# A change to a kernel

A Trainium2 kernel in Tile for eight cores. Each change is traced through the code before it is run; then its result is given, and at the end why.

## The inputs

From the reference program:

~~~python
kernel_name = 'mk_hybrid_d1_jaxref_r8_c690c8'
~~~

The reference program's inputs, by name, type and shape, before any split over the cores:

~~~text
L0_attn_a_x: bfloat16 [1, 1024, 256]
L0_attn_a_Wqkv: bfloat16 [256, 768]
L0_attn_a_Wo: bfloat16 [256, 256]
L0_attn_b_W_c: bfloat16 [256, 64]
L0_attn_b_W_cp: bfloat16 [256, 192]
L0_attn_b_W_qc: bfloat16 [192, 2048]
L0_attn_b_W_qr: bfloat16 [192, 1024]
L0_attn_b_W_kc: bfloat16 [64, 2048]
L0_attn_b_W_kr: bfloat16 [256, 64]
L0_attn_b_W_v: bfloat16 [64, 2048]
L0_attn_b_W_o: bfloat16 [2048, 256]
L0_attn_b_W_idx: bfloat16 [256, 1024]
L0_attn_b_W_gate: bfloat16 [256, 8]
L0_attn_b_W_sq: bfloat16 [128, 128]
L0_attn_b_W_sk: bfloat16 [128, 128]
L0_attn_b_W_sv: bfloat16 [128, 128]
L0_attn_b_W_iout: bfloat16 [128, 256]
L0_ffn_w_fc: bfloat16 [1024, 256]
L0_ffn_w_proj: bfloat16 [256, 1024]
~~~

## The kernel

This version passes the check below. Parts that the changes do not touch are left out, as marked.

~~~python
import math
import numpy as np
from concourse import bass, mybir
from concourse.kernels.custom_comms.mesh import tile_mesh_einops_device
A = mybir.AluOpType
F = mybir.ActivationFunctionType
X = mybir.AxisListType.X
bf = mybir.dt.bfloat16
f32 = mybir.dt.float32
CORES = ("core_a", "core_b", "hbm")
GROUPS = [list(range(8))]
NEG = -1.0e30
QB, QEPS = 128.0, 1e-6
def input_shard_spec():
    c = CORES
    return {
        "L0_attn_a_x": (None, c, None),
        "L0_attn_b_W_qc": (None, c),
        "L0_attn_b_W_qr": (None, c),
        "L0_attn_b_W_kc": (None, c),
        "L0_attn_b_W_v": (None, c),
        "L0_attn_b_W_o": (c, None),
# ... lines 23 to 26 left out
def _rope_tables():
    inv = 1.0 / 10000.0 ** (np.arange(0, 64, 2)[:32].astype(np.float32) / 64)
    fr = np.outer(np.arange(1024, dtype=np.float32), inv)
    cos, sin = np.cos(fr).T, np.sin(fr).T
    c2 = np.concatenate([cos, cos], 0)
    s2 = np.concatenate([-sin, sin], 0)
    t = np.concatenate([c2, s2], 1)
    return np.concatenate([t, t], 0).astype(np.float32)
ET = mybir.EngineType
def kernel(tc, ins, outs):
# ... lines 37 to 39 left out
    with ExitStack() as ctx:
        cp = ctx.enter_context(tc.sbuf_pool(name="const", bufs=1))
        wp = ctx.enter_context(tc.sbuf_pool(name="work", bufs=3))
        ps_s = ctx.enter_context(tc.psum_pool(name="ps_s", bufs=2))
        ps_t = ctx.enter_context(tc.psum_pool(name="ps_t", bufs=3))
# ... lines 45 to 48 left out
        P = lambda n: ins["L0_attn_b_" + n][:, :]
        def sb(name, shape, dt=bf):
            return cp.tile(shape, dt, name=name)
        def wt(name, shape, dt=bf, tag=None):
            return wp.tile(shape, dt, name=name, tag=tag or name)
        def mbank(name, shape, dt=f32):
            return ps_t.tile(shape, dt, name=name, tag="t")
        def vcopy(o, i):
            nc.vector.tensor_copy(out=o, in_=i)
        def acopy(o, i, scale=1.0):
            nc.scalar.activation(out=o, in_=i, func=F.Copy, scale=scale)
        def mm(o, l, r, start, stop):
            nc.tensor.matmul(o, lhsT=l, rhs=r, start=start, stop=stop)
        x0 = sb("x0", [128, 256])
# ... lines 63 to 75 left out
        nc.scalar.dma_start(out=wff[:, 1, :].rearrange("p (t o) -> p t o", t=2),
                            in_=ins["L0_ffn_w_proj"].rearrange("(t p) o -> p t o", p=128))
        def load(name, shape, src):
            t = sb(name, shape)
            nc.sync.dma_start(out=t[:], in_=src)
            return t
# ... lines 82 to 92 left out
        wg = load("wg", [128, 2, 8], P("W_gate").rearrange("(k p) c -> p k c", p=128))
# ... lines 94 to 97 left out
        rt = sb("rt", [128, 2, 1024], f32)
# ... lines 99 to 104 left out
        own_d = nc.inline_tensor(np.tile(np.arange(64, dtype=np.float32), (8, 1)), name="ownid")
# ... lines 106 to 112 left out
        onesf = sb("onesf", [128, 128], f32)
# ... lines 114 to 118 left out
        nc.vector.memset(sgn[:, 2:4], -1.0)
        onesb = sb("onesb", [128, 128])
        nc.vector.memset(onesb[:], 1.0)
        wqp = sb("wqp", [128, 2, 2, 4, 32])
        nc.vector.memset(wqp[:], 0.0)
# ... lines 124 to 127 left out
        mrow = sb("mrow", [128, 1024])
        nc.gpsimd.memset(mrow[:], 0.0)
        nc.gpsimd.affine_select(out=mrow[:, 896:1024], in_=mrow[:, 896:1024], pattern=[[-1, 128]],
                                compare_op=A.is_ge, fill=NEG, base=0, channel_multiplier=1)
        qz = [sb("qz0", [128, 1024]), sb("qz1", [128, 1024])]
        for t in qz:
            nc.gpsimd.memset(t[:], 0.0)
        kTa = sb("kTa", [128, 1024])
        nc.vector.memset(kTa[64:128, :], 0.0)
        nc.vector.memset(kTa[64:65, :], 1.0)
        idb = sb("idb", [128, 128])
        vcopy(idb[:], idf[:])
        def tbank(name, shape, dt=f32):
            return ps_t.tile(shape, dt, name=name, tag="t")
        def warm(n, bank=tbank):
            t = bank("warm", [128, 512])
            for _ in range(n):
                mm(t[:], zero[:, 0:128], zero[:], True, True)
        warm(9)
        def meanvar(x_ap, nm):
            st = wt(nm + "s", [128, 6], f32, "bns")
            nc.vector.bn_stats(out=st[:], in_=x_ap)
            mv = wt(nm + "mv", [128, 2], f32, "mv")
            nc.vector.bn_aggr(out=mv[:], in_=st[:])
            return mv
        def rsqrt(v_ap, eps, nm, c=1.0):
            t = wt(nm + "e", [128, 1], f32, "rse")
            nc.vector.tensor_scalar(out=t[:], in0=v_ap, scalar1=c, scalar2=eps, op0=A.mult, op1=A.add)
            r = wt(nm + "r", [128, 1], f32, "rsr")
            nc.gpsimd.tensor_tensor(out=r[:], in0=t[:], in1=mhalf[:], op=A.pow)
            return r
        def transposes(pt, src, n):
            for j in range(n):
                nc.tensor.transpose(pt[:, j, :], in_=src(j), identity=idb[:])
        def gather(dst, src, pat, stream=None):
            tile_mesh_einops_device(tc, dst, src, repeat=pat, replica_groups=GROUPS, stream=stream)
        mv = meanvar(x0[:], "ln0")
# ... lines 165 to 167 left out
        pt = mbank("ptx", [128, 2, 128], bf)
# ... lines 169 to 178 left out
        gsall = sb("gsall", [128, 8, 2], f32)
        gather(gsall[:], gsum[:], "R p k -> S p R k", "b")
        for j in range(2):
            nc.vector.tensor_scalar_mul(
                out=wqp[:, :, j, 0:2, 0:16],
                in0=wq[:, :, j, :].rearrange("p k (h c) -> p k h c", h=2), scalar1=0.25 if j == 0 else 1.0)
        gam = sb("gam", [128, 3, 2], f32)
        gfc, gpj = gam[:, 0, 0:1], gam[:, 0, 1:2]
        tlo = sb("tlo", [128, 2, 256]); thi = sb("thi", [128, 2, 256])
        wpk = sb("wpk", [128, 512])
        wall = sb("wall", [128, 8, 512])
        fills = []
        held = []
        def filler(pe=None, post=None):
            fills.append((pe, post))
        def step():
            while held:
                held.pop()()
            if fills:
                pe, post = fills.pop(0)
                if pe:
                    pe()
                if post:
                    held.append(post)
        hold = {}
        def g_pe():
            gst = wt("gst", [128, 2], f32)
            nc.vector.reduce_sum(out=gst[:], in_=gsall[:].rearrange("p r k -> p k r"), axis=X)
            hold["g"] = mbank("pg", [128, 2])
            mm(hold["g"][:], onesf[:], gst[:], True, True)
        def g_post():
            nc.vector.tensor_scalar_mul(out=gam[:, 0, :], in0=hold["g"][:], scalar1=1.0 / 262144)
            nc.vector.tensor_scalar(out=gam[:, 1, :], in0=gam[:, 0, :], scalar1=1e-6, scalar2=0.5, op0=A.add, op1=A.mult)
            nc.vector.tensor_scalar(out=gam[:, 2, :], in0=gam[:, 0, :], scalar1=1e-6, scalar2=-0.5, op0=A.add, op1=A.mult)
            for j in range(2):
                nc.gpsimd.tensor_scalar(out=thi[:, j, :], in0=wff[:, j, :], scalar1=gam[:, 1, j:j + 1], scalar2=None, op0=A.is_gt)
                nc.gpsimd.tensor_scalar(out=tlo[:, j, :], in0=wff[:, j, :], scalar1=gam[:, 2, j:j + 1], scalar2=None, op0=A.is_lt)
            nc.gpsimd.tensor_tensor(out=thi[:], in0=thi[:], in1=tlo[:], op=A.subtract)
        def t_pe():
            hold["t"] = mbank("ptw", [128, 4, 128], bf)
            transposes(hold["t"], lambda j: thi[:, j // 2, (j % 2) * 128:(j % 2) * 128 + 128], 4)
        def t_post():
            acopy(wpk[:], hold["t"][:].rearrange("p a b -> p (a b)"))
            gather(wall[:], wpk[:], "R p c -> S p R c", "b")
        sc = 1.0 / math.sqrt(192.0)
        wqT = sb("wqT", [128, 2, 320])
        R0 = sb("R0", [128, 384]); R1 = sb("R1", [64, 384])
        wcpT0 = sb("wcpT0", [128, 2, 128]); wcpT1 = sb("wcpT1", [64, 2, 128])
        wqa = sb("wqa", [128, 2, 384])
        wka = sb("wka", [128, 2, 4, 64])
        wcd = sb("wcd", [128, 2, 2, 64])
        wvo = sb("wvo", [128, 256])
        wvoall = sb("wvoall", [128, 8, 256])
        def ropecols(a, b, src, nh):
            s = src.rearrange("p (h d two) -> p h two d", h=nh, two=2)
            nc.gpsimd.tensor_copy(out=a.rearrange("p (h two d) -> p h two d", h=nh, two=2), in_=s)
            b = b.rearrange("p (h two d) -> p h two d", h=nh, two=2)
            nc.gpsimd.tensor_copy(out=b[:, :, 0, :], in_=s[:, :, 1, :])
            nc.gpsimd.tensor_copy(out=b[:, :, 1, :], in_=s[:, :, 0, :])
        def f_pool():
            ropecols(R0[:, 128:256], R0[:, 256:384], wqr0[:], 2)
            ropecols(R1[:, 128:256], R1[:, 256:384], wqr1[:], 2)
            for k in range(2):
                ropecols(wka[:, k, 0, :], wka[:, k, 2, :], wkr[:, k, :], 1)
            nc.gpsimd.tensor_copy(out=wka[:, :, 1, :], in_=wka[:, :, 0, :])
            nc.gpsimd.tensor_copy(out=wka[:, :, 3, :], in_=wka[:, :, 2, :])
            for d in range(2):
                nc.gpsimd.tensor_copy(out=wcd[:, :, d, :], in_=wc[:])
            nc.gpsimd.tensor_copy(out=widxf[:], in_=widx[:])
            nc.gpsimd.tensor_tensor(out=wof[:], in0=wo[:, 0, :], in1=wo[:, 1, :], op=A.add)
        def f_wqT():
            pt = hold["wqT"] = tbank("pwt", [128, 2, 320], bf)
            for h in range(2):
                hs = slice(h * 128, h * 128 + 128)
                nc.tensor.transpose(pt[:, h, 0:128], in_=wqc0[:, hs], identity=idb[:])
                nc.tensor.transpose(pt[:, h, 128:192], in_=wqc1[:, hs], identity=idb[0:64, 0:64])
                nc.tensor.transpose(pt[:, h, 192:256], in_=wkc[:, hs], identity=idb[0:64, 0:64])
                nc.tensor.transpose(pt[:, h, 256:320], in_=wv[:, hs], identity=idb[0:64, 0:64])
        def f_R():
            pr = hold["R"] = tbank("pr", [128, 256])
            for h in range(2):
                o = (1 - h) * 64
                mm(pr[:, o:o + 64], wqT[:, h, 0:128], wqT[:, h, 192:256], True, True)
                mm(pr[0:64, 128 + o:192 + o], wqT[:, h, 128:192], wqT[:, h, 192:256], True, True)
        def f_R_post():
            acopy(R0[:, 0:128], hold["R"][:, 0:128])
            acopy(R1[:, 0:128], hold["R"][0:64, 128:256])
        def f_cpT():
            pt = hold["cp"] = tbank("pcp", [128, 2, 2, 128], bf)
            for k in range(2):
                nc.tensor.transpose(pt[:, 0, k, :], in_=wcp[:, k, 0:128], identity=idb[:])
                nc.tensor.transpose(pt[0:64, 1, k, :], in_=wcp[:, k, 128:192], identity=idb[:])
        def f_cpT_post():
            acopy(wcpT0[:], hold["cp"][:, 0])
            acopy(wcpT1[:], hold["cp"][0:64, 1])
        def f_wqa(k):
            pr = hold["qa"] = mbank("pr2", [128, 384])
            mm(pr[:], wcpT0[:, k, :], R0[:], True, False)
            mm(pr[:], wcpT1[:, k, :], R1[:], False, True)
        def f_wvo():
            pr = hold["vo"] = mbank("pr3", [128, 256])
            for h in range(2):
                mm(pr[h * 64:h * 64 + 64, :], wqT[:, h, 256:320], wo[:, h, :], True, True)
        wsT = sb("wsT", [128, 3, 128])
        BT = sb("BT", [128, 128], f32)
        GT = sb("GT", [128, 128], f32)
        GW = sb("GW", [128, 256], f32)
        widxf = sb("widxf", [128, 2, 128], f32)
        wof = sb("wof", [128, 256], f32)
        def f_sp0():
            hold["s0"] = mbank("psw", [128, 3, 128], bf)
            transposes(hold["s0"], lambda j: wsm[:, j, :], 3)
        def f_sp1():
            pr = hold["s1"] = mbank("psb", [128, 256])
            mm(pr[:, 0:128], wsT[:, 1, :], wsT[:, 0, :], True, True)
            mm(pr[:, 128:256], wsm[:, 3, :], wsT[:, 2, :], True, True)
        def f_sp1_post():
            acopy(BT[:], hold["s1"][:, 0:128], 1.0 / math.sqrt(128.0))
            acopy(GT[:], hold["s1"][:, 128:256], 0.125)
        def f_sp2():
            hold["s2"] = mbank("psg", [128, 256])
            mm(hold["s2"][:], GT[:], wof[:], True, True)
        def attention(order, qn, kn, kblk, dv, vaug, orow, post, mode, augq=None):
            units = [(t, h) for t in order for h in range(2)]
            n = len(units)
            S, SM, NM, PR, PT, PS = {}, {}, {}, {}, {}, {}
            po = {}
            def e_s(i):
                t, h = units[i]
                S[i] = ps_s.tile([128, 1024], f32, name="s", tag="s")
                nk = (t + 1) * 128
                for c in range(0, nk, 512):
                    w = min(512, nk - c)
                    mm(S[i][:, c:c + w], qn(t, h), kn(h, c // 512, w), True, True)
            def e_max(i):
                t, h = units[i]
                nk = (t + 1) * 128
                if mode(t, h) == "T":
                    SM[i] = wt("smb", [128, 1024], bf)
                    NM[i] = wt("nmb", [128, 1], bf)
                else:
                    SM[i] = wt("sm", [128, 1024], f32)
                    NM[i] = wt("nm", [128, 1], f32)
                nc.vector.tensor_tensor_reduce(out=SM[i][:, 0:nk], in0=S.pop(i)[:, 0:nk], in1=mrow[:, 1024 - nk:],
                                               scale=-1.0, scalar=-NEG, op0=A.add, op1=A.min, accum_out=NM[i][:])
            def e_aug(i):
                t, h = units[i]
                if augq is None or t < 4:
                    return
                pa = mbank("pa", [1, 128])
                mm(pa[:], NM[i][:], idb[:], True, True)
                acopy(augq(t, h), pa[:])
            def e_st(i, b):
                t, h = units[i]
                if mode(t, h) != "T" or b > t:
                    return
                w = min(4, t + 1 - b)
                p = ps_t.tile([128, 4, 128], f32, name="st", tag="t")
                aug = augq is not None and t >= 4
                if not aug:
                    nc.tensor.matmul(p[:, 0:w, :], lhsT=NM[i][:].to_broadcast([128, 128]),
                                     rhs=idb[:].unsqueeze(1).to_broadcast([128, w, 128]), start=True, stop=False,
                                     skip_group_check=True)
                for kb in range(b, b + w):
                    nc.tensor.matmul(p[:, kb - b, :], lhsT=kblk(kb, h), rhs=qn(t, h), start=aug and kb == b,
                                     stop=(kb == b + w - 1 and kb != t), skip_group_check=True)
                if b + w == t + 1:
                    nc.tensor.matmul(p[:, t - b, :], lhsT=mrow[:, 896:1024], rhs=idb[:], start=False, stop=True,
                                     skip_group_check=True)
                PT.setdefault(i, []).append(p)
            def e_exp(i):
                t, h = units[i]
                if mode(t, h) == "T":
                    return
                nk = (t + 1) * 128
                PR[i] = wt("pr_", [128, 1024])
                nc.scalar.activation(out=PR[i][:, 0:nk], in_=SM.pop(i)[:, 0:nk], func=F.Exp, bias=NM.pop(i)[:], scale=-1.0)
            def e_t(i):
                t, h = units[i]
                if mode(t, h) == "T":
                    PS[i] = wt("pT", [128, 8, 128])
                    for b, p in zip(range(0, t + 1, 4), PT.pop(i)):
                        w = min(4, t + 1 - b)
                        nc.scalar.activation(out=PS[i][:, b:b + w, :], in_=p[:, 0:w, :], func=F.Exp)
                    return
                PT[i] = ps_t.tile([128, 8, 128], bf, name="pt", tag="t")
                p = PR.pop(i)
                transposes(PT[i], lambda j: p[:, j * 128:(j + 1) * 128], t + 1)
            def e_ev(i):
                t, h = units[i]
                if mode(t, h) == "T":
                    return
                PS[i] = wt("pT", [128, 8, 128])
                (acopy if mode(t, h) == "A" else vcopy)(PS[i][:, 0:t + 1, :], PT.pop(i)[:, 0:t + 1, :])
            def e_pv(i):
                t, h = units[i]
                if h == 0:
                    po[t] = ps_o.tile([128, 2, dv + 1], f32, name="po", tag="o")
                p = PS.pop(i)
                for kb in range(t + 1):
                    mm(po[t][:, h, :], p[:, kb, :], vaug(kb, h), kb == 0, kb == t)
            def e_norm(i):
                t, h = units[i]
                if h == 0:
                    return
                rc = wt("rc", [128, 2, 1], f32)
                nc.vector.reciprocal(out=rc[:], in_=po[t][:, :, dv:dv + 1])
                nc.vector.tensor_tensor(out=orow(t), in0=po.pop(t)[:, :, 0:dv], in1=rc[:].to_broadcast([128, 2, dv]),
                                        op=A.mult)
                post(t)
            stages = [(e_s, 0), (e_t, 3), (e_ev, 3), (lambda i: e_st(i, 0), 2), (e_exp, 2), (e_pv, 4),
                      (lambda i: e_st(i, 4), 2), (e_max, 1), (e_norm, 5)]
            if augq is not None:
                stages = [(e_s, 0), (e_t, 4), (e_aug, 2), (lambda i: e_st(i, 0), 3), (e_pv, 5),
                          (lambda i: e_st(i, 4), 3), (e_max, 1), (e_norm, 6)]
            for i in range(n + max(lag for _, lag in stages) + 1):
                while augq is not None and held:
                    held.pop()()
                for f, lag in stages:
                    if 0 <= i - lag < n:
                        f(i - lag)
                step()
        def proj(half):
            cs = slice(half * 512, half * 512 + 512)
            p = {}
            for j in (1, 0):
                p[j] = (ps_t if half else ps_s).tile([128, 512], f32, name="pq", tag="t" if half else "s")
                for k in range(2):
                    mm(p[j][:], wqp[:, k, j].rearrange("p a b -> p (a b)"), xTall[:, half * 4:half * 4 + 4, k, :], k == 0, k == 1)
            (acopy if half else vcopy)(kTa[0:64, cs], p[1][0:64, :])
            acopy(qz[0][0:32, cs], p[0][0:32, :])
            (acopy if half else vcopy)(qz[1][32:64, cs], p[0][32:64, :])
        pvh = {}
        def v_half(b):
            def pe():
                pv = pvh[b] = mbank("pv", [128, 4, 32])
                for t in range(4):
                    for k in range(2):
                        mm(pv[:, t, :], xTall[:, b + t, k, :], wq[:, k, 2, :], k == 0, k == 1)
            def post():
                acopy(va[:, b:b + 4, :, 0:16], pvh[b][:].rearrange("p t (h c) -> p t h c", h=2))
            filler(pe, post)
# ... lines 421 to 428 left out
        for _ in range(4):
            filler()
        filler(t_pe, lambda: (t_post(), f_pool()))
        ORDER = [1, 3, 5, 7, 6, 4, 2, 0]
        attention(ORDER,
# ... lines 434 to 436 left out
                  16, lambda kb, h: va[:, kb, h, :],
                  lambda t: oa[:, t, :].rearrange("p (h c) -> p h c", h=2), lambda t: None,
                  lambda t, h: "T", lambda t, h: qz[h][64:65, t * 128:t * 128 + 128])
        while fills or held:
            step()
        f_cpT()
        f_cpT_post()
        f_wqT()
        acopy(wqT[:], hold["wqT"][:])
        warm(3)
        nc.scalar.preload_act_table(F.Gelu)
        sched.close()
        ctx.enter_context(tc.manual_schedule(engines={ET.PE, ET.Activation, ET.DVE, ET.SP}))
        oaall = sb("oaall", [128, 8, 32])
        tile_mesh_einops_device(tc, oaall[:], oa[:], rearrange="R p S c -> S p R c", replica_groups=GROUPS)
        oT = sb("oT", [128, 2, 128])
        oa2 = oaall[:].rearrange("p r c -> p (r c)")
        pt = mbank("pto", [128, 2, 128], bf)
        transposes(pt, lambda j: oa2[:, j * 128:(j + 1) * 128], 2)
        vcopy(oT[:], pt[:])
        px = mbank("px", [128, 256])
        for k in range(2):
            mm(px[:], oT[:, k, :], woa[:, k, :], k == 0, k == 1)
        x1 = sb("x1", [128, 256], f32)
        CL = (QB - QEPS) / QB
        def ffn(px, res, x, dst, nm, before, after):
            ex0 = wt(nm + "ex0", [128, 2], f32, "ex0")
            nc.vector.tensor_tensor_reduce(out=x[:], in0=px, in1=res, scale=1.0, scalar=NEG, op0=A.add, op1=A.max,
                                           accum_out=ex0[:, 0:1])
            st = wt(nm + "s", [128, 6], f32, "bns")
            nc.vector.bn_stats(out=st[:], in_=x[:])
            jk0 = wt(nm + "jk0", [128, 256], bf, "jk0")
            nc.vector.tensor_scalar(out=jk0[:], in0=x[:], scalar1=-1.0, scalar2=None, op0=A.mult, op1=A.max,
                                    accum_out=ex0[:, 1:2])
            mv = wt(nm + "mv", [128, 2], f32, "mv")
            nc.vector.bn_aggr(out=mv[:], in_=st[:])
            sg0 = wt(nm + "sg0", [128, 2], f32, "sg0")
            nc.vector.tensor_scalar(out=sg0[:], in0=sgn[:, 1:3], scalar1=mv[:, 0:1], scalar2=-1.0, op0=A.mult, op1=A.mult)
            r12 = rsqrt(mv[:, 1:2], 1e-11, nm + "1", c=1.0 + 1e-6)
            am = wt(nm + "am", [128, 1], f32, "am")
            nc.vector.tensor_tensor_reduce(out=sg0[:], in0=sg0[:], in1=ex0[:], scale=1.0, scalar=0.0, op0=A.add, op1=A.max,
                                           accum_out=am[:])
            s1 = wt(nm + "s1", [128, 1], f32, "s1")
            nc.gpsimd.tensor_tensor(out=s1[:], in0=r12[:], in1=gfc, op=A.mult)
            nc.gpsimd.tensor_tensor(out=s1[:], in0=s1[:], in1=am[:], op=A.mult)
            qa = wt(nm + "qa", [128, 1], f32, "qa")
            nc.vector.reciprocal(out=qa[:], in_=am[:])
            y = wt(nm + "y", [128, 256], bf, "y")
            nc.vector.tensor_scalar(out=y[:], in0=x[:], scalar1=mv[:, 0:1], scalar2=qa[:], op0=A.subtract, op1=A.mult)
            before()
            def clip(o, i):
                nc.vector.tensor_scalar(out=o, in0=i, scalar1=-CL, scalar2=CL, op0=A.max, op1=A.min)
            pt = mbank("pty", [128, 2, 128], bf)
            transposes(pt, lambda j: y[:, j * 128:(j + 1) * 128], 2)
            yT = wt(nm + "yT", [128, 2, 128], bf, "yT")
            clip(yT[:], pt[:])
            gl = wt(nm + "g", [128, 1024], bf, "gl")
            gs = wt(nm + "gs", [128, 2], f32, "gsum")
            ex = wt(nm + "ex", [128, 4], f32, "ex")
            jk = wt(nm + "jk", [128, 1024], bf, "jk")
            nm2 = wt(nm + "m2", [128, 1], f32, "m2")
            for n in range(2):
                ns = slice(n * 512, n * 512 + 512)
                ph = ps_s.tile([128, 512], f32, name=nm + "h", tag="s")
                for k in range(2):
                    mm(ph[:], yT[:, k, :], wall[:, 4 * n:4 * n + 4, k * 128:k * 128 + 128], k == 0, k == 1)
                nc.scalar.activation(out=gl[:, ns], in_=ph[:], func=F.Gelu, scale=s1[:], accum_out=gs[:, n:n + 1])
                nc.vector.tensor_scalar(out=jk[:, ns], in0=gl[:, ns], scalar1=1.0, scalar2=None, op0=A.mult, op1=A.max,
                                        accum_out=ex[:, n:n + 1])
                if n == 1:
                    nc.vector.tensor_scalar(out=nm2[:], in0=gs[:, 0:1], scalar1=gs[:, 1:2], scalar2=-1.0 / 1024,
                                            op0=A.add, op1=A.mult)
                nc.vector.tensor_scalar(out=jk[:, ns], in0=gl[:, ns], scalar1=-1.0, scalar2=None, op0=A.mult, op1=A.max,
                                        accum_out=ex[:, 2 + n:3 + n])
            sq = wt(nm + "sq", [128, 1], f32, "sq")
# ... lines 512 to 523 left out
            pj = ps_o.tile([128, 256], f32, name=nm + "pj", tag="o")
            pts = []
            for g in range(2):
                nc.vector.tensor_scalar(out=y2[:, g * 512:g * 512 + 512], in0=gl[:, g * 512:g * 512 + 512], scalar1=nm2[:],
                                        scalar2=qa2[:], op0=A.add, op1=A.mult)
                pt = ps_t.tile([128, 4, 128], bf, name=nm + "pt", tag="t")
                transposes(pt, lambda j: y2[:, (4 * g + j) * 128:(4 * g + j + 1) * 128], 4)
                pts.append(pt)
            s2 = wt(nm + "s2", [128, 1], f32, "s2")
            nc.gpsimd.tensor_scalar(out=s2[:], in0=sq[:], scalar1=1.0 / 1024, scalar2=1e-6, op0=A.mult, op1=A.add)
            nc.gpsimd.tensor_tensor(out=s2[:], in0=s2[:], in1=mhalf[:], op=A.pow)
            nc.gpsimd.tensor_tensor(out=s2[:], in0=s2[:], in1=gpj, op=A.mult)
            nc.gpsimd.tensor_tensor(out=s2[:], in0=s2[:], in1=am2[:], op=A.mult)
            for g in range(2):
                clip(y2T[:, 4 * g:4 * g + 4, :], pts[g][:])
                for k in range(4 * g, 4 * g + 4):
                    mm(pj[:], y2T[:, k, :], wall[:, k, 256:512], k == 0, k == 7)
            nc.vector.scalar_tensor_tensor(out=dst[:], in0=pj[:], scalar=s2[:], in1=x[:], op0=A.mult, op1=A.add)
        x2 = sb("x2", [128, 256], f32)
        def before1():
            f_R()
            f_R_post()
            warm(4)
        def after1():
            nc.scalar.preload_act_table(F.Exp)
            warm(7)
        ffn(px[:], x0[:], x1, x2, "f1", before1, after1)
        for h in range(2):
            f_wqa(h)
            acopy(wqa[:, h, :], hold["qa"][:], sc)
        warm(4)
        mv = meanvar(x2[:], "ln3")
        r3 = rsqrt(mv[:, 1:2], 1e-5, "ln3")
        x3h = sb("x3h", [128, 256])
        nc.vector.tensor_scalar(out=x3h[:], in0=x2[:], scalar1=mv[:, 0:1], scalar2=r3[:], op0=A.subtract, op1=A.mult)
        pt = mbank("ptx3", [128, 2, 128], bf)
        transposes(pt, lambda j: x3h[:, j * 128:(j + 1) * 128], 2)
        x3T = sb("x3T", [128, 2, 128])
        vcopy(x3T[:], pt[:])
        x3all = sb("x3all", [128, 8, 2, 128])
        gather(x3all[:], x3T[:], "R p k t -> S p R k t")
        pk = ps_s.tile([128, 512], f32, name="pk", tag="s")
        for j, w in enumerate((wka[:, :, 0:2, :], wka[:, :, 2:4, :], wcd[:])):
            w = w.rearrange("p k d c -> p k (d c)")
            for k in range(2):
                mm(pk[:, j * 128:j * 128 + 128], w[:, k, :], x3T[:, k, :], k == 0, k == 1)
        for k in range(2):
            mm(pk[:, 384:448], x3T[:, k, :], wc[:, k, :], k == 0, k == 1)
        t1 = wt("t1k", [128, 128], f32)
        nc.vector.tensor_tensor(out=t1[:], in0=pk[:, 0:128], in1=rto[:, 0, :], op=A.mult)
        t2 = wt("t2k", [128, 128], f32)
        nc.vector.tensor_tensor(out=t2[:], in0=pk[:, 128:256], in1=rto[:, 1, :], op=A.mult)
        nc.vector.tensor_tensor(out=kpack[0:64, 0:128], in0=t1[0:64, :], in1=t2[0:64, :], op=A.add)
        nc.vector.tensor_tensor(out=kpack[64:128, 128:256], in0=t1[64:128, :], in1=t2[64:128, :], op=A.add)
        acopy(kpack[64:128, 0:128], pk[64:128, 256:384])
        acopy(kpack[0:64, 128:256], pk[0:64, 256:384])
        acopy(kpack[:, 256:320], pk[:, 384:448])
        kall = sb("kall", [128, 8, 322])
        gather(kall[:], kpack[:], "R p f -> S p R f", "b")
        x3f = sb("x3f", [128, 256], f32)
        nc.vector.tensor_scalar(out=x3f[:], in0=x2[:], scalar1=mv[:, 0:1], scalar2=r3[:], op0=A.subtract, op1=A.mult)
        x3l = sb("x3l", [128, 256])
        nc.vector.tensor_tensor(out=x3l[:], in0=x3f[:], in1=x3h[:], op=A.subtract)
        qT = [sb("qT0", [128, 1024]), sb("qT1", [128, 1024])]
        def qproj(half):
            cs = slice(half * 512, half * 512 + 512)
            pp = []
            for j, w in enumerate((wqa[:, :, 128:256], wqa[:, :, 256:384], wqa[:, :, 0:128])):
                p_ = (ps_t if j < 2 else ps_s).tile([128, 512], f32, name="pqk", tag="t" if j < 2 else "s")
                for k in range(2):
                    mm(p_[:], w[:, k, :], x3all[:, half * 4:half * 4 + 4, k, :], k == 0, k == 1)
                pp.append(p_)
            t1 = wt("t1", [128, 512], bf)
            nc.vector.tensor_tensor(out=t1[:], in0=pp[0][:], in1=rt[:, 0, cs], op=A.mult)
            t2 = wt("t2", [128, 512], bf)
            nc.vector.tensor_tensor(out=t2[:], in0=pp[1][:], in1=rt[:, 1, cs], op=A.mult)
            acopy(qT[0][64:128, cs], pp[2][64:128, :])
            acopy(qT[1][0:64, cs], pp[2][0:64, :])
            nc.vector.tensor_tensor(out=qT[0][0:64, cs], in0=t1[0:64, :], in1=t2[0:64, :], op=A.add)
            nc.vector.tensor_tensor(out=qT[1][64:128, cs], in0=t1[64:128, :], in1=t2[64:128, :], op=A.add)
        qproj(0)
        pt = mbank("ptl", [128, 2, 128], bf)
        transposes(pt, lambda j: x3l[:, j * 128:(j + 1) * 128], 2)
        x3lT = sb("x3lT", [128, 2, 128])
        acopy(x3lT[:], pt[:])
        pg = mbank("pgate", [8, 128])
        for i, src in enumerate((x3T, x3lT)):
            for k in range(2):
                mm(pg[:], wg[:, k, :], src[:, k, :], i == 0 and k == 0, i == 1 and k == 1)
        gown = sb("gown", [8, 128], f32)
        acopy(gown[:], pg[:])
        qproj(1)
        topl = sb("topl", [8, 8], f32)
        nc.vector.max(out=topl[:], in_=gown[:])
        cand = sb("cand", [8, 8, 8], f32)
        gather(cand[:], topl[:], "R p t -> S p R t", "b")
        lix = sb("lix", [8, 8], mybir.dt.uint32)
        nc.vector.max_index(out=lix[:], in_max=topl[:], in_values=gown[:])
        cand2 = cand[:].rearrange("p r t -> p (r t)")
        lif = sb("lif", [8, 8], f32)
        top = sb("top", [8, 8], f32)
        tix = sb("tix", [8, 8], mybir.dt.uint32)
        tixf = sb("tixf", [8, 8], f32)
        hit = sb("hit", [8, 8, 8], f32)
        slot = sb("slot", [8, 8], f32)
        dg = sb("dg", [8, 8, 8], f32)
        oh = sb("oh", [128, 64], f32)
        selp = sb("selp", [128, 8, 2, 8], f32)
        selall = sb("selall", [128, 8, 2, 8], f32)
        selx = sb("selx", [128, 2, 8], f32)
        sel = sb("sel", [128, 8], f32)
        su = sb("su", [128, 8], f32)
        smx = sb("smx", [8, 1], f32)
        sp = sb("sp", [8, 8], f32)
        sl = sb("sl", [8, 1], f32)
        zz = sb("zz", [128, 8], f32)
        zs = sb("zs", [128, 1], f32)
        ioc = sb("ioc", [128, 2], f32)
        ioall = sb("ioall", [128, 8, 2], f32)
        iosum = sb("iosum", [128, 2], f32)
        dio = sb("dio", [128, 2, 128])
        def s1():
            nc.vector.max(out=top[:], in_=cand2)
            nc.vector.tensor_scalar_add(out=lif[:], in0=lix[:], scalar1=1.0)
            nc.vector.max_index(out=tix[:], in_max=top[:], in_values=cand2)
        def s2():
            vcopy(tixf[:], tix[:])
            nc.vector.tensor_tensor(out=hit[:], in0=tixf[:].unsqueeze(2).to_broadcast([8, 8, 8]),
                                    in1=own8[:].unsqueeze(1).to_broadcast([8, 8, 8]), op=A.is_equal)
        def s3():
            nc.vector.tensor_tensor(out=hit[:], in0=hit[:], in1=lif[:].unsqueeze(1).to_broadcast([8, 8, 8]), op=A.mult)
            nc.vector.reduce_sum(out=slot[:], in_=hit[:], axis=X)
        def s4():
            nc.vector.tensor_tensor(out=dg[:], in0=slot[:].unsqueeze(1).to_broadcast([8, 8, 8]),
                                    in1=idf[0:8, 0:8].unsqueeze(2).to_broadcast([8, 8, 8]), op=A.mult)
        def s5():
            hold["x"] = mbank("pix", [128, 64])
            mm(hold["x"][:], onesf[0:8, :], dg[:].rearrange("p a b -> p (a b)"), True, True)
        def s5p():
            nc.vector.tensor_scalar(out=oh[:], in0=hold["x"][:], scalar1=tok[:], scalar2=None, op0=A.is_equal)
        def s6():
            hold["l"] = mbank("psl", [128, 128])
            for k in range(2):
                mm(hold["l"][:, k * 64:k * 64 + 64], x3f[:, k * 128:k * 128 + 128], oh[:], True, True)
        def s6p():
            acopy(selp[:].rearrange("p s k i -> p k s i"), hold["l"][:].rearrange("p (k s i) -> p k s i", k=2, s=8))
            tile_mesh_einops_device(tc, selall[:], selp[:], rearrange="R p S k i -> S p R k i", replica_groups=GROUPS,
                                    stream="b")
        def s7():
            nc.vector.reduce_sum(out=selx[:], in_=selall[:].rearrange("p r k i -> p k i r"), axis=X)
        def s8():
            hold["i"] = mbank("pi", [128, 8])
            for k in range(2):
                mm(hold["i"][:], widxf[:, k, :], selx[:, k, :], k == 0, k == 1)
        def s9():
            hold["u"] = mbank("pu", [128, 8])
            mm(hold["u"][:], BT[:], sel[:], True, True)
        def s10():
            hold["S"] = mbank("pS", [8, 8])
            mm(hold["S"][:], sel[:], su[:], True, True)
        def s10p():
            nc.vector.reduce_max(out=smx[:], in_=hold["S"][:], axis=X, negate=True)
            nc.scalar.activation(out=sp[:], in_=hold["S"][:], func=F.Exp, bias=smx[:], accum_out=sl[:])
        def s11():
            nc.vector.reciprocal(out=sl[:], in_=sl[:])
        def s12():
            hold["w"] = mbank("pw", [128, 8])
            mm(hold["w"][:], sl[:].to_broadcast([8, 128]), sp[:], True, True)
        def s12p():
            nc.vector.tensor_tensor(out=zz[:], in0=hold["w"][:], in1=sel[:], op=A.mult)
            nc.vector.reduce_sum(out=zs[:], in_=zz[:], axis=X)
        def s13():
            hold["io"] = mbank("pio", [128, 2])
            for k in range(2):
                mm(hold["io"][:, k:k + 1], GW[:, k * 128:k * 128 + 128], zs[:], True, True)
        def s13p():
            vcopy(ioc[:], hold["io"][:])
            gather(ioall[:], ioc[:], "R p c -> S p R c", "b")
        def s14():
            nc.vector.reduce_sum(out=iosum[:], in_=ioall[:].rearrange("p r c -> p c r"), axis=X)
            for j in range(2):
                nc.vector.tensor_scalar(out=dio[:, j, :], in0=idb[:], scalar1=iosum[:, j:j + 1], scalar2=None, op0=A.mult)
        def wvo_post():
            acopy(wvo[:], hold["vo"][:])
            gather(wvoall[:], wvo[:], "R p c -> S p R c", "b")
        for pe, post in ((f_sp0, lambda: acopy(wsT[:], hold["s0"][:])), (f_sp1, f_sp1_post),
                         (f_sp2, lambda: acopy(GW[:], hold["s2"][:])), (None, s1), (None, s2), (None, s3), (None, s4), (s5, s5p), (s6, s6p), (f_wvo, wvo_post), (None, None),
                         (None, s7), (s8, lambda: vcopy(sel[:], hold["i"][:])), (s9, lambda: vcopy(su[:], hold["u"][:])),
                         (s10, s10p), (None, s11), (s12, s12p), (s13, s13p)):
            filler(pe, post)
        ob = sb("ob", [128, 8, 128])
        obT = sb("obT", [128, 8, 128])
        done = []
        def post(t):
            done.append(t)
            if len(done) % 4 == 0:
                ts = done[-4:]
                ts.sort()
                pt = mbank("pob", [128, 4, 128], bf)
                transposes(pt, lambda j: ob[:, ts[j], :], 4)
                acopy(obT[:, ts[0]::2, :], pt[:])
        KT = [kall[:, :, 0:128], kall[:, :, 128:256]]
        attention(ORDER, lambda t, h: qT[h][:, t * 128:t * 128 + 128],
                  lambda h, c, w: KT[h][:, c * 4:c * 4 + w // 128, :],
                  lambda kb, h: KT[h][:, kb, :],
                  64, lambda kb, h: kall[:, kb, 256:321],
                  lambda t: ob[:, t, :].rearrange("p (h c) -> p h c", h=2), post, lambda t, h: "T")
        oball = sb("oball", [128, 8, 128])
        tile_mesh_einops_device(tc, oball[:], obT[:], rearrange="R p S t -> S p R t", replica_groups=GROUPS)
        while fills or held:
            step()
        nc.scalar.preload_act_table(F.Gelu)
        warm(5)
        s14()
        px = mbank("px3", [128, 256])
        for j in range(2):
            nc.tensor.matmul(px[:, j * 128:j * 128 + 128], lhsT=onesb[:], rhs=dio[:, j, :], start=(j == 0), stop=False,
                             skip_group_check=True)
        for r in range(8):
            nc.tensor.matmul(px[:], lhsT=oball[:, r, :], rhs=wvoall[:, r, :], start=False, stop=(r == 7),
                             skip_group_check=True)
        x3 = sb("x3", [128, 256], f32)
        x4 = sb("x4", [128, 256])
        ffn(px[:], x2[:], x3, x4, "f2", lambda: warm(6), lambda: warm(6))
        fin = sb("fin", [128, 8, 256])
        gather(fin[:], x4[:], "R p c -> S p R c")
        nc.sync.dma_start(out=out[0].rearrange("(r p) f -> p r f", p=128), in_=fin[:])
~~~

## The check

Each version is built for the chip and then run in the instruction-level simulator with its race detector on. The run must end, and the outputs must be finite and agree with the reference within bounds. A version can fail by a data race, a semaphore race, a deadlock, NaN or inf, wrong values, a read of memory that it has not written, or a refusal by the build. The simulator fills memory that was never written with NaN and refuses most reads of bytes that still belong to an earlier tile. Tile gives a tile its slot at its first write; tiles of one tag take their slots in the order in which the code first writes them, while other ready work may be reordered; a deadlock over slots is found when the kernel is built.

## Change 1, to the kernel above

~~~diff
--- before.py
+++ after.py
@@ -137,6 +137,8 @@
         nc.vector.memset(kTa[64:65, :], 1.0)
         idb = sb("idb", [128, 128])
         vcopy(idb[:], idf[:])
+        def sbank(name, shape, dt=f32):
+            return ps_s.tile(shape, dt, name=name, tag="s")
         def tbank(name, shape, dt=f32):
             return ps_t.tile(shape, dt, name=name, tag="t")
         def warm(n, bank=tbank):
@@ -202,14 +204,13 @@
                     held.append(post)
         hold = {}
         def g_pe():
-            gst = wt("gst", [128, 2], f32)
-            nc.vector.reduce_sum(out=gst[:], in_=gsall[:].rearrange("p r k -> p k r"), axis=X)
             hold["g"] = mbank("pg", [128, 2])
-            mm(hold["g"][:], onesf[:], gst[:], True, True)
+            for r in range(8):
+                mm(hold["g"][:], onesf[:], gsall[:, r, :], r == 0, r == 7)
         def g_post():
-            nc.vector.tensor_scalar_mul(out=gam[:, 0, :], in0=hold["g"][:], scalar1=1.0 / 262144)
-            nc.vector.tensor_scalar(out=gam[:, 1, :], in0=gam[:, 0, :], scalar1=1e-6, scalar2=0.5, op0=A.add, op1=A.mult)
-            nc.vector.tensor_scalar(out=gam[:, 2, :], in0=gam[:, 0, :], scalar1=1e-6, scalar2=-0.5, op0=A.add, op1=A.mult)
+            acopy(gam[:, 0, :], hold["g"][:], 1.0 / 262144)
+            nc.gpsimd.tensor_scalar(out=gam[:, 1, :], in0=gam[:, 0, :], scalar1=1e-6, scalar2=0.5, op0=A.add, op1=A.mult)
+            nc.gpsimd.tensor_scalar(out=gam[:, 2, :], in0=gam[:, 0, :], scalar1=1e-6, scalar2=-0.5, op0=A.add, op1=A.mult)
             for j in range(2):
                 nc.gpsimd.tensor_scalar(out=thi[:, j, :], in0=wff[:, j, :], scalar1=gam[:, 1, j:j + 1], scalar2=None, op0=A.is_gt)
                 nc.gpsimd.tensor_scalar(out=tlo[:, j, :], in0=wff[:, j, :], scalar1=gam[:, 2, j:j + 1], scalar2=None, op0=A.is_lt)
@@ -379,13 +380,11 @@
                     mm(po[t][:, h, :], p[:, kb, :], vaug(kb, h), kb == 0, kb == t)
             def e_norm(i):
                 t, h = units[i]
-                if h == 0:
-                    return
-                rc = wt("rc", [128, 2, 1], f32)
-                nc.vector.reciprocal(out=rc[:], in_=po[t][:, :, dv:dv + 1])
-                nc.vector.tensor_tensor(out=orow(t), in0=po.pop(t)[:, :, 0:dv], in1=rc[:].to_broadcast([128, 2, dv]),
-                                        op=A.mult)
-                post(t)
+                nc.vector.tensor_scalar(out=orow(t)[:, h, :], in0=po[t][:, h, 0:dv], scalar1=po[t][:, h, dv:dv + 1],
+                                        scalar2=None, op0=A.divide)
+                if h:
+                    po.pop(t)
+                    post(t)
             stages = [(e_s, 0), (e_t, 3), (e_ev, 3), (lambda i: e_st(i, 0), 2), (e_exp, 2), (e_pv, 4),
                       (lambda i: e_st(i, 4), 2), (e_max, 1), (e_norm, 5)]
             if augq is not None:
@@ -451,10 +450,10 @@
         tile_mesh_einops_device(tc, oaall[:], oa[:], rearrange="R p S c -> S p R c", replica_groups=GROUPS)
         oT = sb("oT", [128, 2, 128])
         oa2 = oaall[:].rearrange("p r c -> p (r c)")
-        pt = mbank("pto", [128, 2, 128], bf)
+        pt = sbank("pto", [128, 2, 128], bf)
         transposes(pt, lambda j: oa2[:, j * 128:(j + 1) * 128], 2)
         vcopy(oT[:], pt[:])
-        px = mbank("px", [128, 256])
+        px = sbank("px", [128, 256])
         for k in range(2):
             mm(px[:], oT[:, k, :], woa[:, k, :], k == 0, k == 1)
         x1 = sb("x1", [128, 256], f32)
@@ -486,7 +485,7 @@
             before()
             def clip(o, i):
                 nc.vector.tensor_scalar(out=o, in0=i, scalar1=-CL, scalar2=CL, op0=A.max, op1=A.min)
-            pt = mbank("pty", [128, 2, 128], bf)
+            pt = sbank("pty", [128, 2, 128], bf)
             transposes(pt, lambda j: y[:, j * 128:(j + 1) * 128], 2)
             yT = wt(nm + "yT", [128, 2, 128], bf, "yT")
             clip(yT[:], pt[:])
@@ -543,7 +542,7 @@
         def before1():
             f_R()
             f_R_post()
-            warm(4)
+            warm(7)
         def after1():
             nc.scalar.preload_act_table(F.Exp)
             warm(7)
@@ -556,7 +555,7 @@
         r3 = rsqrt(mv[:, 1:2], 1e-5, "ln3")
         x3h = sb("x3h", [128, 256])
         nc.vector.tensor_scalar(out=x3h[:], in0=x2[:], scalar1=mv[:, 0:1], scalar2=r3[:], op0=A.subtract, op1=A.mult)
-        pt = mbank("ptx3", [128, 2, 128], bf)
+        pt = sbank("ptx3", [128, 2, 128], bf)
         transposes(pt, lambda j: x3h[:, j * 128:(j + 1) * 128], 2)
         x3T = sb("x3T", [128, 2, 128])
         vcopy(x3T[:], pt[:])
@@ -585,40 +584,51 @@
         x3l = sb("x3l", [128, 256])
         nc.vector.tensor_tensor(out=x3l[:], in0=x3f[:], in1=x3h[:], op=A.subtract)
         qT = [sb("qT0", [128, 1024]), sb("qT1", [128, 1024])]
-        def qproj(half):
-            cs = slice(half * 512, half * 512 + 512)
-            pp = []
-            for j, w in enumerate((wqa[:, :, 128:256], wqa[:, :, 256:384], wqa[:, :, 0:128])):
-                p_ = (ps_t if j < 2 else ps_s).tile([128, 512], f32, name="pqk", tag="t" if j < 2 else "s")
+        pq = [ps_s.tile([128, 2, 512], f32, name="pqa", tag="s"), ps_s.tile([128, 2, 512], f32, name="pql", tag="s")]
+        pqs = [(pq[0][:, 0, :], pq[0][:, 1, :], pq[1][:, 0, :])]
+        pqs.append([tbank("pq", [128, 512])[:] for _ in range(3)])
+        for half in range(2):
+            for p_, w in zip(pqs[half], (wqa[:, :, 128:256], wqa[:, :, 256:384], wqa[:, :, 0:128])):
                 for k in range(2):
-                    mm(p_[:], w[:, k, :], x3all[:, half * 4:half * 4 + 4, k, :], k == 0, k == 1)
-                pp.append(p_)
-            t1 = wt("t1", [128, 512], bf)
-            nc.vector.tensor_tensor(out=t1[:], in0=pp[0][:], in1=rt[:, 0, cs], op=A.mult)
-            t2 = wt("t2", [128, 512], bf)
-            nc.vector.tensor_tensor(out=t2[:], in0=pp[1][:], in1=rt[:, 1, cs], op=A.mult)
-            acopy(qT[0][64:128, cs], pp[2][64:128, :])
-            acopy(qT[1][0:64, cs], pp[2][0:64, :])
-            nc.vector.tensor_tensor(out=qT[0][0:64, cs], in0=t1[0:64, :], in1=t2[0:64, :], op=A.add)
-            nc.vector.tensor_tensor(out=qT[1][64:128, cs], in0=t1[64:128, :], in1=t2[64:128, :], op=A.add)
-        qproj(0)
-        pt = mbank("ptl", [128, 2, 128], bf)
-        transposes(pt, lambda j: x3l[:, j * 128:(j + 1) * 128], 2)
+                    mm(p_, w[:, k, :], x3all[:, half * 4:half * 4 + 4, k, :], k == 0, k == 1)
+        qt = {}
+        def q_mul(half, j):
+            t = qt[half, j] = wt("t%d" % (j + 1), [128, 512], bf)
+            nc.vector.tensor_tensor(out=t[:], in0=pqs[half][j], in1=rt[:, j, half * 512:half * 512 + 512], op=A.mult)
+        def q_add(half, h):
+            r = slice(h * 64, h * 64 + 64)
+            nc.vector.tensor_tensor(out=qT[h][r, half * 512:half * 512 + 512], in0=qt[half, 0][r, :], in1=qt[half, 1][r, :],
+                                    op=A.add)
+        def q_lat(half, h):
+            r = slice(64 - h * 64, 128 - h * 64)
+            acopy(qT[h][r, half * 512:half * 512 + 512], pqs[half][2][r, :])
+        for h in range(2):
+            q_lat(0, h)
+        for j in range(2):
+            q_mul(0, j)
+        for h in range(2):
+            q_add(0, h)
+        q_mul(1, 0)
+        for h in range(2):
+            q_lat(1, h)
         x3lT = sb("x3lT", [128, 2, 128])
-        acopy(x3lT[:], pt[:])
-        pg = mbank("pgate", [8, 128])
-        for i, src in enumerate((x3T, x3lT)):
-            for k in range(2):
-                mm(pg[:], wg[:, k, :], src[:, k, :], i == 0 and k == 0, i == 1 and k == 1)
         gown = sb("gown", [8, 128], f32)
-        acopy(gown[:], pg[:])
-        qproj(1)
         topl = sb("topl", [8, 8], f32)
-        nc.vector.max(out=topl[:], in_=gown[:])
         cand = sb("cand", [8, 8, 8], f32)
-        gather(cand[:], topl[:], "R p t -> S p R t", "b")
         lix = sb("lix", [8, 8], mybir.dt.uint32)
-        nc.vector.max_index(out=lix[:], in_max=topl[:], in_values=gown[:])
+        def g1():
+            pt = hold["l"] = mbank("ptl", [128, 2, 128], bf)
+            transposes(pt, lambda j: x3l[:, j * 128:(j + 1) * 128], 2)
+        def g2():
+            pg = hold["g"] = mbank("pgate", [8, 128])
+            for i, src in enumerate((x3T, x3lT)):
+                for k in range(2):
+                    mm(pg[:], wg[:, k, :], src[:, k, :], i == 0 and k == 0, i == 1 and k == 1)
+        def g2p():
+            acopy(gown[:], hold["g"][:])
+            nc.vector.max(out=topl[:], in_=gown[:])
+            gather(cand[:], topl[:], "R p t -> S p R t", "b")
+            nc.vector.max_index(out=lix[:], in_max=topl[:], in_values=gown[:])
         cand2 = cand[:].rearrange("p r t -> p (r t)")
         lif = sb("lif", [8, 8], f32)
         top = sb("top", [8, 8], f32)
@@ -638,8 +648,6 @@
         sl = sb("sl", [8, 1], f32)
         zz = sb("zz", [128, 8], f32)
         zs = sb("zs", [128, 1], f32)
-        ioc = sb("ioc", [128, 2], f32)
-        ioall = sb("ioall", [128, 8, 2], f32)
         iosum = sb("iosum", [128, 2], f32)
         dio = sb("dio", [128, 2, 128])
         def s1():
@@ -697,54 +705,61 @@
             for k in range(2):
                 mm(hold["io"][:, k:k + 1], GW[:, k * 128:k * 128 + 128], zs[:], True, True)
         def s13p():
-            vcopy(ioc[:], hold["io"][:])
-            gather(ioall[:], ioc[:], "R p c -> S p R c", "b")
+            vcopy(obT[:, :, 64:66], hold["io"][:].unsqueeze(1).to_broadcast([128, 8, 2]))
         def s14():
-            nc.vector.reduce_sum(out=iosum[:], in_=ioall[:].rearrange("p r c -> p c r"), axis=X)
+            nc.vector.reduce_sum(out=iosum[:], in_=oball[:, :, 64:66].rearrange("p r c -> p c r"), axis=X)
             for j in range(2):
                 nc.vector.tensor_scalar(out=dio[:, j, :], in0=idb[:], scalar1=iosum[:, j:j + 1], scalar2=None, op0=A.mult)
         def wvo_post():
             acopy(wvo[:], hold["vo"][:])
             gather(wvoall[:], wvo[:], "R p c -> S p R c", "b")
+        filler(lambda: q_mul(1, 1))
+        filler(lambda: (q_add(1, 0), g1()), lambda: acopy(x3lT[:], hold["l"][:]))
+        filler(lambda: (q_add(1, 1), g2()), g2p)
         for pe, post in ((f_sp0, lambda: acopy(wsT[:], hold["s0"][:])), (f_sp1, f_sp1_post),
-                         (f_sp2, lambda: acopy(GW[:], hold["s2"][:])), (None, s1), (None, s2), (None, s3), (None, s4), (s5, s5p), (s6, s6p), (f_wvo, wvo_post), (None, None),
-                         (None, s7), (s8, lambda: vcopy(sel[:], hold["i"][:])), (s9, lambda: vcopy(su[:], hold["u"][:])),
-                         (s10, s10p), (None, s11), (s12, s12p), (s13, s13p)):
+                         (None, s1), (None, s2), (None, s3), (None, s4), (s5, s5p), (s6, s6p), (f_wvo, wvo_post),
+                         (f_sp2, lambda: acopy(GW[:], hold["s2"][:])), (None, s7), (s8, lambda: vcopy(sel[:], hold["i"][:])),
+                         (s9, lambda: vcopy(su[:], hold["u"][:])), (s10, s10p), (None, s11), (s12, s12p), (s13, s13p)):
             filler(pe, post)
         ob = sb("ob", [128, 8, 128])
-        obT = sb("obT", [128, 8, 128])
-        done = []
+        obT = sb("obT", [128, 8, 66], f32)
+        obTb = obT[:].bitcast(bf)
+        group = []
         def post(t):
-            done.append(t)
-            if len(done) % 4 == 0:
-                ts = done[-4:]
-                ts.sort()
-                pt = mbank("pob", [128, 4, 128], bf)
-                transposes(pt, lambda j: ob[:, ts[j], :], 4)
-                acopy(obT[:, ts[0]::2, :], pt[:])
+            group.append(t)
+            if len(group) == 2 or t in (0, 2):
+                ts = sorted(group)
+                group.clear()
+                pt = mbank("pob", [128, len(ts), 128], bf)
+                transposes(pt, lambda j: ob[:, ts[j], :], len(ts))
+                acopy(obTb[:, ts[0]:ts[-1] + 1:2, 0:128], pt[:])
         KT = [kall[:, :, 0:128], kall[:, :, 128:256]]
         attention(ORDER, lambda t, h: qT[h][:, t * 128:t * 128 + 128],
                   lambda h, c, w: KT[h][:, c * 4:c * 4 + w // 128, :],
                   lambda kb, h: KT[h][:, kb, :],
                   64, lambda kb, h: kall[:, kb, 256:321],
                   lambda t: ob[:, t, :].rearrange("p (h c) -> p h c", h=2), post, lambda t, h: "T")
-        oball = sb("oball", [128, 8, 128])
+        oball = sb("oball", [128, 8, 66], f32)
         tile_mesh_einops_device(tc, oball[:], obT[:], rearrange="R p S t -> S p R t", replica_groups=GROUPS)
         while fills or held:
             step()
         nc.scalar.preload_act_table(F.Gelu)
         warm(5)
+        px = sbank("px3", [128, 256])
+        oballb = oball[:].bitcast(bf)
+        for r in range(8):
+            nc.tensor.matmul(px[:], lhsT=oballb[:, r, 0:128], rhs=wvoall[:, r, :], start=(r == 0), stop=False,
+                             skip_group_check=True)
         s14()
-        px = mbank("px3", [128, 256])
         for j in range(2):
-            nc.tensor.matmul(px[:, j * 128:j * 128 + 128], lhsT=onesb[:], rhs=dio[:, j, :], start=(j == 0), stop=False,
-                             skip_group_check=True)
-        for r in range(8):
-            nc.tensor.matmul(px[:], lhsT=oball[:, r, :], rhs=wvoall[:, r, :], start=False, stop=(r == 7),
+            nc.tensor.matmul(px[:, j * 128:j * 128 + 128], lhsT=onesb[:], rhs=dio[:, j, :], start=False, stop=(j == 1),
                              skip_group_check=True)
         x3 = sb("x3", [128, 256], f32)
         x4 = sb("x4", [128, 256])
         ffn(px[:], x2[:], x3, x4, "f2", lambda: warm(6), lambda: warm(6))
         fin = sb("fin", [128, 8, 256])
-        gather(fin[:], x4[:], "R p c -> S p R c")
-        nc.sync.dma_start(out=out[0].rearrange("(r p) f -> p r f", p=128), in_=fin[:])
+        ov = out[0].rearrange("(r p) f -> p r f", p=128)
+        for i, eng in enumerate((nc.sync, nc.scalar)):
+            ps = slice(i * 64, i * 64 + 64)
+            gather(fin[ps], x4[ps], "R p c -> S p R c", "b" if i else None)
+            eng.dma_start(out=ov[ps], in_=fin[ps])
~~~

### Trace

1. Hunks in order.
- `sbank`: allocates from `ps_s`, tag "s".
- `g_pe`/`g_post`: eight accumulating matmuls over `gsall[:, r, :]`; `gam` is written by ACT and Pool.
- `e_norm`: one divide per head, pointer scalar from `po`.
- `pto`, `px`, `pty`, `ptx3` move from tag "t" to "s"; `warm(4)` becomes `warm(7)`.
- `qproj` becomes `pqa`/`pql` (tag "s"), three `pq` (tag "t"), `q_mul`, `q_add`, `q_lat`; the gate becomes `g1`, `g2`, `g2p`.
- `ioc`/`ioall` disappear; their values ride in `obT[:, :, 64:66]`.
- The filler list is reordered, three entries are put in front, `(None, None)` is dropped.
- `post` flushes pairs and singles; `obT` is [128, 8, 66] f32 with a bf16 view.
- `px3` takes the `oball` matmuls first; `fin` is sent in two halves.

2. `g_pe`: `r == 0` starts and `r == 7` stops, so the sum over ranks and partitions matches the former reduce and matmul. `g_post` reads PSUM only with `acopy` on ACT; the Pool instructions read `gam` and `wff` in SBUF. The Trainium skill's PSUM page bars Pool from PSUM, and no operand breaks that. `gam[:, 0, :]` is written before rows 1 and 2 read it.

3. `e_norm`: does a divide with in0 and scalar1 both in PSUM break the rule of one PSUM tensor input? The PSUM page says pointer scalars do not count. Output is [128, dv], matching in0. For h=0 the norm (lag 5) is written after `e_pv` of h=1 (lag 4). That `kb == 0` start clears bits of the bank, not data, so head 0's columns survive. `po.pop(t)` is taken only at h=1.

4. Tag "s" has 2 slots of 4 KiB. Sequence: `pto`, `px`, `pty`, `ph0`, `ph1`. `pty` follows the `oT` copy; `ph0` follows the first reduce that reads `px`; `ph1` follows `clip`. Next `ptx3`, `pk`, `pqa`, `pql`: `pqa` needs the `x3T` copy, `pql` the `pk` readers, all written earlier. S[0] needs `q_mul(0,1)`, S[1] needs `q_lat(0,h)`, both earlier. At the end, `px3`, `pty`, `ph0`, `ph1` repeat the first pattern. No cycle there.

5. Query rows: `q_lat(half,0)` fills rows 64:128 of `qT[0]`, `q_add(half,0)` rows 0:64; h=1 is the mirror. Is columns 512:1024 ready in time? Unit 4 (t=5) is scored at i=4; `q_add(1,0)` is written at step 1 and `q_add(1,1)` at step 2. Both precede it.

6. `obT`: 66 f32 are 132 bf16; columns 0:128 carry the transposes and f32 64:66 carry `io`. Flushes [1,3], [5,7], [4,6], [2], [0] write slices 1:4:2, 5:8:2, 4:7:2, 2:3:2, 0:1:2, so all eight are covered. There are 3 + 17 = 20 fillers and the loop runs 16 + 5 + 1 = 22 iterations. `s13` is popped at i=19 and `s13p` runs at i=20, before the gather. Every byte sent has been written.

7. Filler data order: indices are q_mul 0, g1 1, g2 2, f_sp0 3, f_sp1 4, s1 5, s2 6, s3 7, s4 8, s5 9, s6 10, f_wvo 11, f_sp2 12, s7 13, s8 14, s9 15, s10 16, s11 17, s12 18, s13 19. GW is written at step 13 and read at 19; `selall` is reduced at step 14 before `s8`. Data order holds.

8. Tag "t" has `bufs=3`, one bank each. Is there always a slot when the new, more frequent `pob` is first written? Within iteration i the order is `e_t(i-3)`, `e_st(i-2,0)`, `e_pv`, `e_st(i-2,4)`, `e_norm(i-5)` with `post`, then `step()`, which runs the held post of the previous filler. So a filler tile from step i-1 is still live while `post` allocates `pob`. Flushes fall at u=3, 7, 11, 13, 15, hence i=8, 12, 16, 18, 20.

9. i=8: unit 6 (t=7) holds two `st` tiles; the previous filler is index 7, `(None, s3)`, with no bank. Two plus `pob` is three, which fits. i=16: unit 14 (t=0) holds one `st`, previous filler `pu`; three again. At i=18 and i=20 no `st` tile is created any more (units end at 15), so these fit too.

10. i=12: unit 10 is t=4, so `e_st(10,0)` has w=4 and `e_st(10,4)` has w=1: two tiles, in the slots `e_t(9)` released. The previous filler is index 11, `f_wvo`, and its `hold["vo"]` holds the third slot. `post(7)` makes the group [5,7] and allocates `pob`: a fourth tile for three slots.

11. What can release one? `vo` is released by `acopy(wvo[:], hold["vo"][:])` in `wvo_post`, popped by `step()` at i=12, after `post`. The two `st` tiles are released by the Exp of `e_t(10)` at i=13. All of these are ACT instructions written after `acopy(obTb[...], pt[:])`. That copy waits for the `pob` transposes on PE, which wait for a slot.

12. Could ACT run `wvo_post` first? `manual_schedule(engines={ET.PE, ET.Activation, ET.DVE, ET.SP})` has been entered, so ACT keeps the written order; the skill also gives ACT a strict FIFO. The cycle is: `pob` copy, `pob` transposes, slot, later ACT copy.

13. Was this met before the change? The flush at i=12 existed, but index 11 was `(None, s7)`, because `f_wvo` was at 9 followed by `(None, None)`. No filler bank was live then. The three new entries and the reorder moved `f_wvo` to 11.

14. Remaining places: `px3` starts over all 256 columns at r=0 and the two `dio` matmuls accumulate in halves, with `skip_group_check`. The halves of `fin` have disjoint partitions and each DMA reads its own half.

15. Weighing: data, shapes and tag "s" hold up. The circular wait on tag "t" at i=12 follows from the written order on every core and would be found while slots are assigned, before any value is computed. The forecast is a deadlock over PSUM slots.

Verdict before the run: it deadlocks (chance of passing: 8 in 100).

### Result

The version deadlocked.

~~~text
concourse.bass_interp.DeadlockException: Deadlock detected!
Tile pob_1320 (needed by I-1321, InstMatmult from kernel.py::163) is waiting for a slot of tag 't' of pool 'ps_t' (bufs=3); all of that tag's slots are held by pr3_1290, st_1298, st_1312.
If the tiles on a line above must be live at the same time, raise bufs= for their tag or give some of them another tag.
Core 0, ins I-1322, InstMatmult from kernel.py::163 deadlocked waiting for instruction I-1321, InstMatmult from kernel.py::163 to start in instruction I-1322
Core 0, ins I-1323, InstActivation from kernel.py::59 deadlocked waiting for instruction I-1321, InstMatmult from kernel.py::163 to complete in instruction I-1323
Core 0, ins I-1323, InstActivation from kernel.py::59 deadlocked waiting for instruction I-1322, InstMatmult from kernel.py::163 to complete in instruction I-1323
Core 0, ins I-1324, InstActivation from kernel.py::59 deadlocked waiting for instruction I-1323, InstActivation from kernel.py::59 to start in instruction I-1324
Core 0, ins I-1329, InstRemoteDMABroadcastHostgenTriggerAnt from custom_comms/mesh.py::144 deadlocked waiting for instruction I-1324, InstActivation from kernel.py::59 to complete in instruction I-1329
Core 0, ins I-1330, InstRemoteWaitInc from custom_comms/mesh.py::156 deadlocked waiting for instruction I-1329, InstRemoteDMABroadcastHostgenTriggerAnt from custom_comms/mesh.py::144 to complete in instruction I-1330
Core 0, ins I-1332, InstMatmult from kernel.py::61 deadlocked waiting for instruction I-1321, InstMatmult from kernel.py::163 to start in instruction I-1332
Core 0, ins I-1332, InstMatmult from kernel.py::61 deadlocked waiting for instruction I-1322, InstMatmult from kernel.py::163 to start in instruction I-1332
Core 0, ins I-1334, InstMatmult from kernel.py::61 deadlocked waiting for instruction I-1332, InstMatmult from kernel.py::61 to start in instruction I-1334
Core 0, ins I-1336, InstActivation from kernel.py::363 deadl
~~~

## Trying a fix

Steps 10 to 12 found this fault: pob_1320 is the [5, 7] flush, pr3_1290 is the f_wvo bank, and st_1298 and st_1312 belong to unit 10. A repair must leave filler index 11 without a bank; an empty entry before f_wvo does that and keeps the new order.

~~~diff
--- before.py
+++ after.py
@@ -718,5 +718,5 @@
         filler(lambda: (q_add(1, 1), g2()), g2p)
         for pe, post in ((f_sp0, lambda: acopy(wsT[:], hold["s0"][:])), (f_sp1, f_sp1_post),
-                         (None, s1), (None, s2), (None, s3), (None, s4), (s5, s5p), (s6, s6p), (f_wvo, wvo_post),
+                         (None, s1), (None, s2), (None, s3), (None, s4), (s5, s5p), (s6, s6p), (None, None), (f_wvo, wvo_post),
                          (f_sp2, lambda: acopy(GW[:], hold["s2"][:])), (None, s7), (s8, lambda: vcopy(sel[:], hold["i"][:])),
                          (s9, lambda: vcopy(su[:], hold["u"][:])), (s10, s10p), (None, s11), (s12, s12p), (s13, s13p)):
~~~

At i=12 only two st tiles and pob share the three slots. At i=13 pr3 joins two st tiles after the pob copy. At i=16 one st, pi and pob fit; later flushes meet no st. With 21 fillers s13 runs at i=20 and s13p at i=21, the last iteration, still before the gather of obT. The main risk is a hidden fault in the split fin gathers or in px3. Chance of passing: 80 in 100.

The patched version stopped with an error in the simulator.

~~~text
concourse.bass_interp.WorkerFailure: Worker process crashed during simulation: 1 (exit code 1), 2 (exit code 1), 3 (exit code 1), 4 (exit code 1), 5 (exit code 1), 6 (exit code 1), 7 (exit code 1), 8 (exit code 1)
Worker 1 raised NotImplementedError: DVE TensorScalarPtr wait:S[PE_88]>=84 out=[dt.bfloat16@oa_270_set+32:[[256, 128], [1, 16]]] in=[dt.float32@po_373_set:[[34, 128], [1, 16]], dt.float32@po_373_set+16:[[34, 128], [1, 1]]] op0=AluOpType.divide reverse0=False op1=AluOpType.bypass reverse1=False apply_transpose=False is_tensor_scalar_addr=False is_scalar_tensor_tensor=False is_tensor_tensor_scan=False negate_second_output=False  layer=timed_kernel: divide has no VectorE implementation on trn2 (neuron-cc rejects it); use GpSimd
(The other workers' errors are in this exception's `raised`, and on stderr.)
~~~

### A second try, on top of the first

The slot deadlock is gone, and a second fault that it hid now shows: the build passes, and the simulator stops. Worker 1 names a VectorE TensorScalarPtr with divide, for which trn2 has no VectorE form. Its output is oa_270_set, and its inputs are 16 columns and 1 column of po_373_set, with a row of 34 = 2 * 17. That is `e_norm` for h=0 in the first attention, whose dv is 16; change 1 set `op0=A.divide` there, and the second attention shares the line. The message advises GpSimd, but `po` lies in PSUM, which Pool cannot read. The repair must divide by the same column on VectorE: a reciprocal of one head's column into SBUF, then a multiply with it as pointer scalar. This keeps the norm per head. No other printed line divides.

~~~diff
--- before.py
+++ after.py
@@ -381,6 +381,8 @@
             def e_norm(i):
                 t, h = units[i]
-                nc.vector.tensor_scalar(out=orow(t)[:, h, :], in0=po[t][:, h, 0:dv], scalar1=po[t][:, h, dv:dv + 1],
-                                        scalar2=None, op0=A.divide)
+                rc = wt("rc", [128, 1], f32)
+                nc.vector.reciprocal(out=rc[:], in_=po[t][:, h, dv:dv + 1])
+                nc.vector.tensor_scalar(out=orow(t)[:, h, :], in0=po[t][:, h, 0:dv], scalar1=rc[:],
+                                        scalar2=None, op0=A.mult)
                 if h:
                     po.pop(t)
~~~

Both instructions have forms used elsewhere in the kernel, and the product is that of the version before the change. Each `rc` tile is read by the next DVE instruction, so its three slots turn over without a wait cycle, and both readers of `po` stay before `po.pop(t)`. The risk lies in what the stop hid: the f32 carrier `obT` with its bf16 view, the open group in `px3`, and the two-stream gather of `fin`. Chance of passing: 80 in 100.

The patched version passed the check.

The run confirms both repairs together; the patched version was not run on a chip. The empty entry cures the deadlock at the cost of a later place in the filler list for `f_wvo` and all after it, and it puts back a `(None, None)` that the change had dropped. "must leave filler index 11 without a bank" is too strong: emitting the held post in `post` before `mbank("pob", ...)` would also free a slot. `pr3` joins earlier than the first try says: `f_wvo` is now index 12, so `pr3` is written in the `step()` of i=12, after the `pob` copy, and at i=13 it is still live beside the two `st` tiles of unit 11. The "must" of the second try is also too strong: ScalarE could do the multiply with the reciprocal as its `scale`. The head-by-head norm stays, with one reciprocal more per pair.

## Why change 1 failed

Slots are given at first write, in written order within a tag, as the check states. A fourth tile must wait until one of the three is freed. Here all three holders are freed by ACT instructions written after the `pob` copy, ACT keeps the written order, and that copy waits for the transposes that need the slot. A freeing copy on an engine that is not held behind `pob` could still have run. Before the change `(None, s7)` stood at index 11 and held no bank.

The second rule comes from the simulator's message: VectorE on trn2 has no implementation of the `divide` operation. Before the change `e_norm` used a reciprocal and a multiply, so the rule was never met.

On a chip. The build stops while the instructions are being ordered, so no program exists and nothing reaches a chip.

The trace in hindsight. The forecast of a deadlock was right. Steps 8 to 12 decided it, and step 10 named the three holders.

Step 12 rested partly on what `manual_schedule` does, which is not printed; the message's wait of I-1324 on I-1323 agrees with it.

Step 3 checked where the operands of the divide lie and its output shape, but not whether VectorE has the operation, so the weighing in step 15 missed a second fault. The deadlock hid it, and even a correct slot order would have failed the check. The patched version keeps one norm per head but takes a reciprocal first, so the passing run bears out the order in step 3 and not the divide.

The patched version has 21 fillers in 22 iterations: `s13` runs at i=20 and `s13p` at i=21, the last iteration. One more entry in front would leave `s13p` to the `while fills or held` loop, which is written after the gather of `obT`.

To carry over. When deferred filler work shares a PSUM tag with the main loop and its order or the flush points change, count the live tiles of that tag wherever one is first written, each flush included. Count a filler tile as live if its releasing copy stands behind the new tile's own work in the written order of an engine that `manual_schedule` holds to that order. When a change brings in a new operation, check that the engine has it, besides where its operands lie.
